# A change to a kernel

A Trainium2 kernel in raw Bass. Each change is traced through the code before it is run; then its result is given, and at the end why.

## The inputs

The reference program's inputs, by name, type and shape:

~~~text
x: float32 [32, 256, 512]
ctx_512: float32 [32, 256, 256]
L0_xattn_Wq: float32 [512, 512]
L0_xattn_bq: float32 [512]
L0_xattn_Wk: float32 [256, 512]
L0_xattn_bk: float32 [512]
L0_xattn_Wv: float32 [256, 512]
L0_xattn_bv: float32 [512]
L0_xattn_gamma: float32 [512]
L0_xattn_beta: float32 [512]
L1_xattn_Wq: float32 [512, 512]
L1_xattn_bq: float32 [512]
L1_xattn_Wk: float32 [256, 512]
L1_xattn_bk: float32 [512]
L1_xattn_Wv: float32 [256, 512]
L1_xattn_bv: float32 [512]
L1_xattn_Wo: float32 [512, 512]
L1_xattn_bo: float32 [512]
~~~

## The kernel

This version passes the check below. Parts that the changes do not touch are left out, as marked.

~~~python
from contextlib import ExitStack
import concourse.bass as bass
from concourse import mybir
F32 = mybir.dt.float32
F32R = mybir.dt.float32r
ALU = mybir.AluOpType
ACT = mybir.ActivationFunctionType
AX_X = mybir.AxisListType.X
P = 128
BANKS = 8
LOWEST = -3.4028235e38
EPS = 1e-6
# ... lines 13 to 21 left out
PREP1C = [("wvo", 0), ("u1", 0), ("wvo", 1), ("c1", 0), ("bo1", 0)]
# ... lines 23 to 52 left out
class Iteration:
    def __init__(self, pairs, known, j=None):
        self.pairs, self.known, self.j = pairs, known, j
        self.front = j is not None or known < pairs
        self.back = j is not None or known > 0
# ... lines 58 to 81 left out
def two_cross_attentions(nc, x, ctx, wq0, bq0, wk0, bk0, wv0, bv0, gamma, beta,
                         wq1, bq1, wk1, bk1, wv1, bv1, wo1, bo1, out):
    S, T, D = x.shape
    M, C = ctx.shape[1:]
# ... lines 86 to 88 left out
    RT, RM = T // P, M // P
# ... lines 90 to 95 left out
    with ExitStack() as whole:
        def sb(name, shape, dt=F32, scope=whole):
            return scope.enter_context(nc.sbuf_tensor(name, shape, dt))
# ... lines 99 to 116 left out
        bv0_b = sb("bv0_b", [P, D])
        gamma_b = sb("gamma_b", [P, D])
        beta_b = sb("beta_b", [P, D])
# ... lines 120 to 143 left out
        with ExitStack() as stage1:
            wq1_sb = sb("wq1_sb", [P, KD, D], scope=stage1)
            wqT1 = sb("wqT1", [P, KD, D], scope=stage1)
            wk1_sb = sb("wk1_sb", [P, KC, D], scope=stage1)
# ... lines 148 to 151 left out
            bo1_b = sb("bo1_b", [P, D], scope=stage1)
# ... lines 153 to 161 left out
        E1 = sb("e1", [P, 2, RT, M])
        R = sb("r", [P, J, D])
        r1s, negmx1, neg1, sum1, rinv1 = (sb(n, [P, J]) for n in ("r1s", "negmx1", "neg1", "sum1", "rinv1"))
        stats = sb("stats", [P, J, 6])
        mv = sb("mv", [P, J, 2])
        var_eps = sb("var_eps", [P, J])
        rstd, shift = sb("rstd", [P, J]), sb("shift", [P, RT])
        waited = sb("waited", [P, 2])
        minus_half = sb("minus_half", [P, J])
        filled = [sem(f"filled{b}") for b in range(BANKS)]
        emptied = [sem(f"emptied{b}") for b in range(BANKS)]
        x_loaded = [sem("x_even_loaded"), sem("x_odd_loaded")]
        ctx_loaded = sem("ctx_loaded")
        last_stored = sem("last_stored")
        ROWS = 4
        rows_in_or_stored = sem("rows_in_or_stored")
        wq0_loaded = [sem(f"wq0_block{k}_loaded") for k in range(KD)]
        wk0_loaded = [sem(f"wk0_block{c}_loaded") for c in range(KC)]
        loaded = {n: sem(f"{n}_loaded") for n in
                  ("wv0", "rows0", "bk1", "cols", "wq1", "wk1", "wv1", "wo1")}
        ident_ready, consts_ready, zeroed = sem("ident_ready"), sem("consts_ready"), sem("zeroed")
        wv0_hi, wv0_ready, gscale_ready = sem("wv0_rounded"), sem("wv0_ready"), sem("gscale_ready")
        dots_ready, u_ready, c_ready = sem("dots_ready"), sem("u_ready"), sem("c_ready")
        betaq_products, betaq_ready = sem("betaq_products"), sem("betaq_ready")
        bq1_complete, bq1_loaded = sem("bq1_complete"), sem("bq1_loaded")
        bvwo_ready, beta_added = sem("bvwo_ready"), sem("beta_added_to_bo")
        prep_hi, first_hi = sem("prep_hi"), sem("first_weights_hi")
        hi = {n: sem(f"{n}_hi_ready") for n in ("xT", "cT", "cn", "y", "w", "wc", "nT", "y1", "pt", "pc")}
        cn_lo, w_lo_added = sem("cn_lo_ready"), sem("w_lo_added")
        r0_written, rb_loaded = sem("r0_rows_written"), sem("rb_loaded")
        r0_ready, r0s_ready, exp0_ready = sem("r0_ready"), sem("r0s_ready"), sem("exp0_ready")
        xprod_ready, r1s_ready = sem("xprod_ready"), sem("r1s_ready")
        neg0_ready, rinv0_ready = sem("neg0_ready"), sem("rinv0_ready")
        bias_ready, x_biased = sem("bias_ready"), sem("x_biased")
        stats_ready, mv_ready = sem("stats_ready"), sem("mv_ready")
        var_ready, rstd_ready, n_ready = sem("var_ready"), sem("rstd_ready"), sem("n_ready")
        shift_ready = sem("shift_ready")
        prod_ready, r1_ready = sem("prod_ready"), sem("r1_ready")
        negmx1_ready, neg1_ready, rinv1_ready = sem("negmx1_ready"), sem("neg1_ready"), sem("rinv1_ready")
        scaled_ready, resid_ready = sem("scaled_ready"), sem("resid_ready")
        block = whole.enter_context(nc.Block())
        def at(tile):
            return psum[BANK[tile]]
        def wait_filled(eng, it, name, k=0):
            eng.wait_ge(filled[BANK[name, k]], it.fill((name, k)))
        def wait_emptied(eng, it, name, k=0):
            eng.wait_ge(emptied[BANK[name, k]], it.fill((name, k)))
        before_last = Iteration(PAIRS, PAIRS - 1)
        def probs0(b, mt):
            return at(("s0", b))[:, mt * T:(mt + 1) * T]
        def residual_of(it):
            return XN[1 - before_last.parity] if it.last else R
        def run(eng, iteration):
            iteration(Iteration(PAIRS, 0))
            with eng.Fori(0, (PAIRS - 2) // 2) as j:
                iteration(Iteration(PAIRS, 1, j))
                iteration(Iteration(PAIRS, 2, j))
            iteration(Iteration(PAIRS, PAIRS - 1))
            iteration(Iteration(PAIRS, PAIRS))
        @block.sync
        def _(sp):
            def known_early(it, value):
                if it.j is not None:
                    sp.compute_val(value)
                return value
            def rows_of(t, start):
                return t[bass.ds(start, J * P), :].rearrange("(j p) d -> p j d", p=P)
            def by_partition(v):
                return v.rearrange("(k p) -> p k", p=P)
            sp.dma_start(wq0_sb[:, 0, :], wq0[0:P, :]).then_inc(wq0_loaded[0], 16)
            for c in range(KC):
                sp.dma_start(wk0_sb[:, c, :], wk0[c * P:(c + 1) * P, :]).then_inc(wk0_loaded[c], 16)
            for k in range(1, KD):
                sp.dma_start(wq0_sb[:, k, :], wq0[k * P:(k + 1) * P, :]).then_inc(wq0_loaded[k], 16)
            for t, v in ((bq0_b, bq0), (bk0_b, bk0)):
                sp.dma_start(t[:], v.partition_broadcast(P)).then_inc(loaded["rows0"], 16)
# ... lines 238 to 254 stand in the diff
                    sp.wait_ge(rb_loaded, spread_before)
                sp.dma_start(r0_rows.rearrange("(p j) -> p j", p=P), r0s[:]).then_inc(r0_written, 16)
            def spread_r0(written, biased):
                sp.wait_ge(r0_written, written)
                sp.wait_ge(x_biased, biased)
                sp.dma_start(RB[:], r0_rows.partition_broadcast(P)).then_inc(rb_loaded, 16)
            def iteration(it):
                if it.more:
                    r0_made = known_early(it, it.times(1, 2))
                    r0_spread = known_early(it, it.times(16, 0)) if it.back else None
                    r0_in_rows = known_early(it, it.times(16, 16))
                    rb_free = known_early(it, it.times(J, J))
                    upcoming = known_early(it, it.times(J * P, J * P))
                    cT_filled = known_early(it, it.fill(("cT", KC - 1)))
                    cn_cut = known_early(it, it.times(1, 1))
                if it.back and not it.last:
                    finished = known_early(it, it.times(J * P, -J * P))
                    n_made = known_early(it, it.times(J, 0))
                    out_made = [known_early(it, it.fill(("out", j))) for j in range(J)]
                if it.more:
                    if it.back:
                        sp.wait_ge(n_ready, n_made)
                    sp.dma_start(XN[1 - it.parity][:], rows_of(x_rows, upcoming))\
                        .then_inc(x_loaded[1 - it.parity], 16)
                    if not it.back:
                        sp.dma_start(wo1_sb[:], wo1.rearrange("(k p) e -> p k e", p=P)).then_inc(loaded["wo1"], 16)
                    sp.wait_ge(filled[BANK["cT", KC - 1]], cT_filled)
                    sp.wait_ge(cn_lo, cn_cut)
                    sp.dma_start(ctxn[:], rows_of(ctx_rows, upcoming)).then_inc(ctx_loaded, 16)
                    write_r0(r0_made, r0_spread)
                    spread_r0(r0_in_rows, rb_free)
                if it.back and not it.before_last and not it.last:
                    for j in range(J):
                        sp.wait_ge(emptied[BANK["out", j]], out_made[j])
                    sp.dma_start(rows_of(out_rows, finished), R[:]).then_inc(rows_in_or_stored, 16)
                if it.last:
                    for j in range(J):
                        wait_emptied(sp, *((it, "late", j) if j in LATE else (before_last, "out", j)))
                    sp.dma_start(rows_of(out_rows, (PAIRS - 2) * J * P), R[:]).then_inc(rows_in_or_stored, 16)
                    for j in range(J - 1):
                        wait_emptied(sp, it, "out", j)
                        start = ((PAIRS - 1) * J + j) * P
                        sp.dma_start(out_rows[start:start + P, :], residual_of(it)[:, j, :]).then_inc(last_stored, 16)
                    start = (PAIRS * J - 1) * P
                    for tile, cols in ((("out", J - 1), slice(0, D // 2)), (("end", 0), slice(D // 2, D))):
                        wait_emptied(sp, it, *tile)
                        sp.dma_start(out_rows[start:start + P, cols], residual_of(it)[:, J - 1, cols])\
                            .then_inc(last_stored, 16)
            run(sp, iteration)
            sp.wait_ge(rows_in_or_stored, 16 * (ROWS + PAIRS - 1))
            sp.wait_ge(last_stored, 16 * (J + 1))
        @block.tensor
        def _(pe):
            def begin(it, name, k=0):
                n = it.fill((name, k))
                if it.j is not None or n > 1:
                    pe.wait_ge(emptied[BANK[name, k]], n - 1)
                return at((name, k))
            def end(mm, name, k=0):
                mm.then_inc(filled[BANK[name, k]], 1)
            def passes(w, m):
                return ((w[0], m[0]), (w[0], m[1]), (w[1], m[0]))
            def product(dst, terms, last=True, first=True):
                for n, (w, m) in enumerate(terms):
                    mm = pe.matmul(dst, w, m, start=first and n == 0, stop=last and n == len(terms) - 1)
                return mm
            def transposes(it, name, k, blocks):
                dst = begin(it, name, k)
                for n, src in enumerate(blocks):
                    mm = pe.transpose(dst[:, n * P:(n + 1) * P], src, ident[:])
                end(mm, name, k)
            def weight_product(it, k):
                dst = begin(it, "wqk1", k)
                end(product(dst[:, 0:C + 1], [(wqT1[:, e, k * P:(k + 1) * P], wkT1[:, e, 0:C + 1]) for e in range(KD)]),
# ... lines 329 to 390 left out
            def prepare1a(it):
                pe.wait_ge(loaded["wq1"], 16)
                for e in range(KD):
                    transposes(it, "wqT1", e, [wq1_sb[:, k, e * P:(e + 1) * P] for k in range(KD)])
                transpose_kv(it, "wkT1", wk1_sb, loaded["wk1"])
                transpose_kv(it, "wvT1", wv1_sb, loaded["wv1"])
            def prepare1b(it):
# ... lines 398 to 401 left out
                pe.wait_ge(loaded["bk1"], 16)
                for k in range(KD):
                    weight_product(it, k)
            def prepare1c(it):
                for g in range(2):
                    wait_emptied(pe, it, "wvT1", g)
                pe.wait_ge(loaded["wo1"], 16)
# ... lines 409 to 419 left out
                dst = begin(it, "bo1")
                end(product(dst[:], [(ones_r[:].bitcast(F32), bvwo[:, 0, :])]), "bo1")
# ... lines 422 to 464 left out
            def scores1(it):
# ... lines 466 to 471 left out
                for b in range(2):
                    dst = begin(it, "s1", b)
                    for tt in range(RT):
# ... lines 475 to 508 left out
            def transpose_probs(it, b):
                wait_emptied(pe, it, "s1", b)
                transposes(it, "pt", b, [E1[:, b, tt, mt * P:(mt + 1) * P] for mt in range(RM) for tt in range(RT)])
            def apply(it, name, j, source, left, right):
                b, tt = divmod(j, RT)
# ... lines 514 to 520 left out
            def late_half(it, j, ct):
                b, tt = divmod(j, RT)
# ... lines 523 to 535 left out
            def last_output(it):
                j = J - 1
                b, tt = divmod(j, RT)
# ... lines 539 to 545 left out
            def iteration(it):
                begin_it = it.j is None and it.known == 0
                if begin_it:
                    prepare0(it)
                if it.front:
                    transpose_inputs(it)
                    project(it, "y", "xT", WQK[0], XT)
                if begin_it:
# ... lines 554 to 559 left out
                if begin_it:
# ... lines 561 to 563 left out
                elif it.front:
                    scores0(it)
                if begin_it:
# ... lines 567 to 572 left out
                if it.front:
# ... lines 574 to 580 left out
                if it.front:
                    if begin_it:
# ... lines 583 to 593 left out
                for b in range(2):
                    if it.front and not it.before_last:
# ... lines 596 to 599 left out
                if begin_it:
# ... lines 601 to 613 left out
        def _(act):
# ... lines 615 to 658 left out
            def cut_v0(it):
                act.wait_ge(loaded["wv0"], 16)
# ... lines 661 to 666 left out
            def bv_wo(it, blocks):
                act.wait_ge(loaded["wo1"], 16)
                act.wait_ge(loaded["cols"], 16 * 2)
# ... lines 670 to 703 left out
            def softmax1(it):
                for b in range(2):
                    for tt in range(RT):
                        q = b * RT + tt
# ... lines 708 to 711 left out
            def bias_of_rows(it, j):
                wait_emptied(act, it, "rs")
                act.activation(bias[j], bv0_b[:], ACT.Copy, scale=rs[:, j:j + 1]).then_inc(bias_ready, 1)
            def normalise_first_rows(it):
# ... lines 716 to 718 left out
                for j in range(RT):
# ... lines 720 to 739 left out
            def iteration(it):
                begin_it = it.j is None and it.known == 0
                if begin_it:
                    prepare0(it)
                if it.front:
# ... lines 745 to 750 left out
                    if begin_it:
# ... lines 752 to 755 left out
                if begin_it:
                    act.wait_ge(c_ready, 1)
                if it.front:
                    for c in range(KC):
                        round_bank(it, "y", c, Y[0][:, c, :], bias=ccol[0][:, c:c + 1])
                if begin_it:
# ... lines 762 to 766 left out
                if begin_it:
# ... lines 768 to 771 left out
                if it.front:
                    exponentials0(it)
                    weights0(it)
                if begin_it:
                    act.wait_ge(rows_in_or_stored, 16 * ROWS)
# ... lines 777 to 780 left out
                if it.front and not begin_it:
# ... lines 782 to 794 left out
                            normalise_first_rows(it)
                if it.more and it.back:
                    next_row_terms0(it)
                if it.front and it.back and not it.before_last:
                    row_terms(it, (0, 1), 0)
            run(act, iteration)
        @block.vector
        def _(dve):
            counted = {"prep": 0, "dots": 0}
            def low(it, name, k, dst, high, bias=None, per=0, back=0):
                dve.wait_ge(hi[name], it.times(per, k + 1 - back * per))
                src = at((name, k))[:]
                if bias is not None:
                    i = dve.scalar_tensor_tensor(dst, src, bias, high.bitcast(F32), ALU.add, ALU.subtract)
                else:
                    i = dve.tensor_tensor(dst, src, high.bitcast(F32), ALU.subtract)
                i.then_inc(emptied[BANK[name, k]], 1)
            def low_weights(it, name, k, parts, bank_parts, scales):
                counted["prep"] += len(parts)
                dve.wait_ge(prep_hi, counted["prep"])
                for (high, lo), src, scale in zip(parts, bank_parts, scales):
                    i = dve.scalar_tensor_tensor(lo, src, scale, high.bitcast(F32), ALU.mult, ALU.subtract)
                i.then_inc(emptied[BANK[name, k]], 1)
            def low_wqk(it, L, scale_of, pairs_of_blocks=range(KD // 2)):
                for g in pairs_of_blocks:
                    bank = at((f"wqk{L}", g))
                    low_weights(it, f"wqk{L}", g, [[h[:, 2 * g + n, :] for h in WQK[L]] for n in range(2)],
                                [bank[:, n * C:(n + 1) * C] for n in range(2)],
                                [scale_of(2 * g + n) for n in range(2)])
            def dot(dst, a, b, scratch, part=None):
                n = counted["dots"]
                counted["dots"] += 1
                if n >= J:
                    dve.wait_ge(dots_ready, n - J + 1)
                i = dve.tensor_tensor_reduce(scratch[:, n % J if part is None else part, :], a, b, 1.0, 0.0, ALU.mult, ALU.add, dst)
                i.then_inc(dots_ready, 1)
            def dots_done():
                dve.wait_ge(dots_ready, counted["dots"])
            def wq_bk(L, wq, bk, blocks):
                for k in blocks:
                    dot(dots[L][:, k:k + 1], wq[:, k, :], bk[:], N)
            def wk_bq(L, wk, bq, bk, scratch):
                for c in range(KC):
                    dot(dots[L][:, KD + c:KD + c + 1], wk[:, c, :], bq[:], scratch)
                dot(dots[L][:, KD + KC:], bk[:], bq[:], scratch)
                dots_done()
                dve.tensor_scalar(ccol[L], dots[L][:, KD:], SCALE, None, ALU.mult).then_inc(c_ready, 1)
            def prepare0(it):
                def cut_wq0(k):
                    dve.wait_ge(first_hi, k + 3 if k else 1)
                    part = slice(k * P, (k + 1) * P)
                    dve.tensor_tensor(WQT0[1][:, :, part], at(("wqT0", k))[:].rearrange("p (e d) -> p e d", e=KD),
                                      WQT0[0][:, :, part].bitcast(F32), ALU.subtract)\
                       .then_inc(emptied[BANK["wqT0", k]], 1)
                cut_wq0(0)
                for g in range(2):
                    dve.wait_ge(first_hi, 2 + g)
                    dve.tensor_tensor(WKT0[1][:, 2 * g:2 * g + 2, :],
                                      at(("wkT0", g))[:].rearrange("p (k c) -> p k c", c=C),
                                      WKT0[0][:, 2 * g:2 * g + 2, :].bitcast(F32), ALU.subtract)\
                       .then_inc(emptied[BANK["wkT0", g]], 1)
                for k in range(1, KD):
                    cut_wq0(k)
                dve.wait_ge(loaded["rows0"], 16 * 2)
                for c in range(KC):
                    dve.wait_ge(wk0_loaded[c], 16)
                wk_bq(0, wk0_sb, bq0_b, bk0_b, N)
                low_wqk(it, 0, lambda k: SCALE)
            def row_terms0(it):
                for k in range(KD):
                    dve.wait_ge(wq0_loaded[k], 16)
                wq_bk(0, wq0_sb, bk0_b, range(KD))
                dots_done()
                dve.tensor_scalar(terms[0][:, :KD], dots[0][:, :KD], SCALE, None, ALU.mult).then_inc(u_ready, 1)
# ... lines 869 to 874 stand in the diff
                dve.wait_ge(wv0_hi, 1)
                dve.tensor_tensor(WV0[1][:], wv0_sb[:], WV0[0][:].bitcast(F32), ALU.subtract).then_inc(wv0_ready, 1)
            def prepare1b(it, g):
                for k in (2 * g, 2 * g + 1):
                    bank, scale = at(("wqk1", k)), gscale[:, k:k + 1]
                    dve.wait_ge(prep_hi, counted["prep"] + 1)
                    dve.tensor_scalar(terms[1][:, k:k + 1], bank[:, C:C + 1], scale, None, ALU.mult).then_inc(u_ready, 1)
                    low_weights(it, "wqk1", k, [[h[:, k, :] for h in WQK[1]]], [bank[:, 0:C]], [scale])
            def complete_bq1():
                dve.wait_ge(betaq_ready, KD)
                dve.wait_ge(bq1_loaded, 16)
                dve.tensor_tensor(betaq[:], bq1_col[:], betaq[:], ALU.add).then_inc(bq1_complete, 1)
            def column_terms1(it):
                wait_filled(dve, it, "c1")
                bank = at(("c1", 0))
                for c in range(KC):
                    q = slice(c * P, (c + 1) * P)
                    dve.tensor_tensor_reduce(E0[:, 0, 0, q], bank[:, q], ident[:], SCALE, 0.0,
                                             ALU.mult, ALU.add, ccol[1][:, c:c + 1])
                dve.tensor_scalar(ccol[1][:, KC:KC + 1], bank[:, C:C + 1], SCALE, None, ALU.mult)\
                   .then_inc(emptied[BANK["c1", 0]], 1)
            def finish_beta(it):
                dve.wait_ge(beta_added, 1)
                wait_filled(dve, it, "bo1")
                dve.tensor_tensor(beta_b[:], at(("bo1", 0))[:], bo1_b[:], ALU.add)\
                   .then_inc(emptied[BANK["bo1", 0]], 1)
            def low_wvo(it, c):
                low_weights(it, "wvo", c, [[h[:, c, :] for h in WVO]], [at(("wvo", c))[:]], [1.0])
            def first_row_terms0():
                dve.wait_ge(x_loaded[0], 16)
                wait_emptied(dve, Iteration(PAIRS, 0), "u0")
                for j in range(J):
                    if j:
                        dve.wait_ge(r0_ready, j)
                    dve.tensor_tensor_reduce(RB[:], XN[0][:, j, :], u_b[0][:], 1.0, 0.0, ALU.mult,
                                             ALU.add, r0[:, j:j + 1]).then_inc(r0_ready, 1)
                dve.wait_ge(r0_ready, J)
                dve.tensor_scalar(r0s[:], r0[:], ccol[0][:, KC:KC + 1], None, ALU.add).then_inc(r0s_ready, 1)
            def maxima0(it):
                begin_it = it.j is None and it.known == 0
                row_term = RB[:].rearrange("q (j p) -> q j p" if begin_it else "q (p j) -> q j p", j=J)
                for b in range(2):
                    if b == 0:
                        if begin_it:
                            wait_emptied(dve, it, "rb")
                        else:
                            dve.wait_ge(rb_loaded, it.times(16, 0))
                    wait_filled(dve, it, "s0", b)
                    dve.memset(waited[:, b:b + 1], 0.0)
                    for mt in range(RM):
                        q = b * RM + mt
                        i = dve.tensor_tensor_reduce(E0[:, b, mt, :].rearrange("q (j p) -> q j p", p=P),
                                                     probs0(b, mt).rearrange("q (j p) -> q j p", p=P),
                                                     row_term[:, b * RT:(b + 1) * RT, :], -1.0, -LOWEST, ALU.add, ALU.min,
                                                     neg0[:, q:q + 1])
                    i.then_inc(neg0_ready, 1)
            def maxima1(it):
                dve.wait_ge(r1s_ready, it.times(1, 0))
                for b in range(2):
                    wait_filled(dve, it, "s1", b)
                    q = slice(b * RT, (b + 1) * RT)
                    dve.tensor_reduce(negmx1[:, q], at(("s1", b))[:].rearrange("p (t m) -> p t m", t=RT), AX_X,
                                      ALU.max, negate=True).then_inc(negmx1_ready, 1)
                    dve.wait_ge(negmx1_ready, it.times(2, b - 1))
                    for q in range(b * RT, (b + 1) * RT):
                        dve.tensor_scalar(neg1[:, q:q + 1], negmx1[:, q:q + 1], r1s[:, q:q + 1], r1s[:, q:q + 1],
                                          ALU.subtract, ALU.add).then_inc(neg1_ready, 1)
            def normalise0(it):
                for b in range(2):
                    dve.wait_ge(exp0_ready, it.times(2, b + 1))
                    q = slice(b * RM, (b + 1) * RM)
                    dve.reciprocal(rinv0[:, q], sum0[:, q]).then_inc(rinv0_ready, 1)
                for b in range(2):
                    for mt in range(RM):
                        q = b * RM + mt
                        if mt == 0:
                            dve.wait_ge(hi["w"], it.times(2 * RM, (b + 1) * RM))
                        i = dve.scalar_tensor_tensor(W[1][:, b, mt, :], probs0(b, mt), rinv0[:, q:q + 1],
                                                     W[0][:, b, mt, :].bitcast(F32), ALU.mult, ALU.subtract)
                    i.then_inc(emptied[BANK["s0", b]], 1)
            def output(it, j, name="out", pair_of=None):
                wait_filled(dve, it, name, j)
                dve.wait_ge(resid_ready, (pair_of or it).times(J, j + 1 - J))
                r = residual_of(pair_of or it)
                dve.scalar_tensor_tensor(r[:, j, :], at((name, j))[:], rinv1[:, j:j + 1], r[:, j, :],
                                         ALU.mult, ALU.add).then_inc(emptied[BANK[name, j]], 1)
            def last_output(it):
                r = residual_of(it)
                for tile, cols in ((("out", J - 1), slice(0, D // 2)), (("end", 0), slice(D // 2, D))):
                    wait_filled(dve, it, *tile)
                    dve.wait_ge(resid_ready, it.times(J, 0))
                    dve.scalar_tensor_tensor(r[:, J - 1, cols], at(tile)[:, cols], rinv1[:, J - 1:J],
                                             r[:, J - 1, cols], ALU.mult, ALU.add).then_inc(emptied[BANK[tile]], 1)
            def norm_and_output(it):
                xn = XN[it.parity]
                def add(j):
                    wait_filled(dve, it, "pr", j)
                    dve.wait_ge(x_biased, it.times(J, j + 1))
                    dve.tensor_tensor(xn[:, j, :], at(("pr", j))[:], xn[:, j, :], ALU.add)\
                       .then_inc(emptied[BANK["pr", j]], 1)
                def statistics(j):
                    wait_emptied(dve, it, "pr", j)
                    dve.bn_stats(stats[:, j, :], xn[:, j, :]).then_inc(stats_ready, 1)
                def aggregate(b):
                    for j in range(b * RT, (b + 1) * RT):
                        dve.bn_aggr(mv[:, j, :], stats[:, j, :]).then_inc(mv_ready, 1)
                    dve.wait_ge(mv_ready, it.times(J, (b + 1) * RT))
                    q = slice(b * RT, (b + 1) * RT)
                    dve.tensor_scalar(var_eps[:, q], mv[:, q, 1], EPS, None, ALU.add).then_inc(var_ready, 1)
                def normalise(j):
                    dve.wait_ge(rstd_ready, it.times(2, j // RT + 1))
                    dve.tensor_scalar(N[:, j, :], xn[:, j, :], mv[:, j, 0:1], rstd[:, j:j + 1], ALU.subtract,
                                      ALU.mult).then_inc(n_ready, 1)
                def cut_pc(b):
                    low(it, "pc", b, halves(PC[1], b), halves(PC[0], b), per=2, back=1)
                def cut_pt(b):
                    low(it, "pt", b, halves(PT[1], b), halves(PT[0], b), per=2, back=1)
                if it.front:
                    add(0)
                    statistics(0)
                    add(1)
                if it.back:
                    cut_pt(0)
                    cut_pt(1)
                    if it.last:
                        output(it, 3, "late", before_last)
                if it.front:
                    statistics(1)
                if it.back:
                    wait_emptied(dve, it, "s1", 1)
                    if it.last:
# ... lines 1006 to 1013 stand in the diff
                    statistics(2)
                if it.before_last:
                    add(3)
                    dve.wait_ge(rstd_ready, it.times(2, 1))
                    dve.scalar_tensor_tensor(shift[:], mv[:, 0:RT, 0], -1.0, rstd[:, 0:RT], ALU.mult,
                                             ALU.mult).then_inc(shift_ready, 1)
                    statistics(3)
                    dve.wait_ge(stats_ready, it.times(J, J))
                    aggregate(1)
                if it.back:
                    cut_pc(0)
                if it.front:
                    if it.back:
                        wait_filled(dve, it, "nT", KD - 1)
                        dve.wait_ge(scaled_ready, it.times(J, 0))
                    if not it.before_last:
                        normalise(0)
                        normalise(1)
                if it.before_last:
# ... lines 1033 to 1038 stand in the diff
                    statistics(3)
                if it.back:
                    cut_pc(1)
                if it.back:
                    dve.wait_ge(rinv1_ready, it.times(1, 0))
                    output(it, 0)
                    if it.front and not it.before_last:
                        dve.wait_ge(stats_ready, it.times(J, J))
                    if not it.before_last:
                        output(it, 1)
                if it.front and not it.before_last:
                    if not it.back:
                        dve.wait_ge(stats_ready, it.times(J, J))
                    aggregate(1)
                if not it.back:
                    low_wvo(it, 1)
                    column_terms1(it)
                if it.back and not it.before_last:
                    output(it, 2)
                if it.front and not it.before_last:
                    normalise(2)
                    normalise(3)
                if it.last:
                    last_output(it)
                elif it.back and not it.before_last:
                    output(it, 3)
                if not it.back:
                    finish_beta(it)
            def halves(t, b):
                return t[:, b].rearrange("p k t -> p (k t)")
            def iteration(it):
                begin_it = it.j is None and it.known == 0
                if begin_it:
                    prepare0(it)
                if it.front:
                    for k in range(KD):
                        low(it, "xT", k, XT[1][:, k, :], XT[0][:, k, :], per=KD)
                    for c in range(KC):
                        low(it, "cT", c, CT[it.parity][1][:, c, :], CT[it.parity][0][:, c, :], per=KC)
                    if begin_it:
                        row_terms0(it)
                    for c in range(KC):
                        low(it, "y", c, Y[1][:, c, :], Y[0][:, c, :], bias=ccol[0][:, c:c + 1], per=KC)
                    if begin_it:
                        first_row_terms0()
                if begin_it:
                    prepare1a(it)
                    dve.wait_ge(hi["cn"], 1)
                    dve.tensor_tensor(CN[0][1][:], ctxn[:], CN[0][0][:].bitcast(F32), ALU.subtract).then_inc(cn_lo, 1)
                    cut_v0(it)
                if it.back:
                    for k in range(KD):
                        low(it, "nT", k, NT[1][:, k, :], NT[0][:, k, :], per=KD, back=1)
                if it.last:
                    output(it, 1, "late", before_last)
                if it.front:
                    maxima0(it)
# ... lines 1096 to 1101 stand in the diff
                        low(it, "y1", c, Y1[1][:, c, :], Y1[0][:, c, :], bias=ccol[1][:, c:c + 1], per=KC, back=1)
                if it.front:
                    wait_filled(dve, it, "rs")
                    for j in range(J):
                        q = slice(j * P, (j + 1) * P)
                        i = dve.tensor_tensor_reduce(halves(E0, 0)[:, q], at(("rs", 0))[:, q], ident[:], 1.0, 0.0,
                                                     ALU.mult, ALU.add, rs[:, j:j + 1])
                    i.then_inc(emptied[BANK["rs", 0]], 1)
                    if begin_it:
                        prepare1b(it, 1)
                    for b in range(1 if begin_it else 0, 2):
                        low(it, "wc", b, halves(WC[1], b), halves(WC[0], b), per=2)
                if it.back:
                    maxima1(it)
                if it.last:
                    output(it, 2, "late", before_last)
                norm_and_output(it)
            run(dve, iteration)
        @block.gpsimd
        def _(pool):
            pool.memset(ones_r[:].bitcast(F32), 1.0).then_inc(consts_ready, 1)
            pool.memset(ident[:], 0.0).then_inc(ident_ready, 1)
            pool.wait_ge(ident_ready, 1)
            pool.affine_select(out=ident[:], in_=ident[:], compare_op=ALU.not_equal, fill=1.0, base=0,
                               pattern=[[-1, P]], channel_multiplier=1).then_inc(ident_ready, 1)
            pool.memset(minus_half[:], -0.5).then_inc(consts_ready, 1)
            pool.wait_ge(consts_ready, 2)
            def cut_ctx(it):
                pool.wait_ge(hi["cn"], it.times(1, 1))
                pool.tensor_tensor(CN[it.parity][1][:], ctxn[:], CN[it.parity][0][:].bitcast(F32), ALU.subtract)\
                    .then_inc(cn_lo, 1)
            def beta_products():
                pool.wait_ge(rows_in_or_stored, 16 * ROWS)
                pool.wait_ge(dots_ready, KD + KC + 1)
                for e in range(KD):
                    wait_emptied(pool, Iteration(PAIRS, 0), "wqT1", e)
                    pool.tensor_tensor(N[:, e, :], wqT1[:, e, :], beta_b[:], ALU.mult).then_inc(betaq_products, 1)
            def bv_wo_sum(half):
                pool.wait_ge(bvwo_ready, KD + 2 - half)
                pool.tensor_tensor(bvwo[:, 0:half, :], bvwo[:, 0:half, :], bvwo[:, half:2 * half, :],
                                   ALU.add).then_inc(bvwo_ready, 1)
            def rstd_of(it, b):
                pool.wait_ge(var_ready, it.times(2, b + 1))
                q = slice(b * RT, (b + 1) * RT)
                pool.tensor_tensor(rstd[:, q], var_eps[:, q], minus_half[:, q], ALU.pow).then_inc(rstd_ready, 1)
            def row_products(it, blocks, back):
                for j in blocks:
                    pool.wait_ge(n_ready, it.times(J, max(j, blocks[-1]) + 1 - back * J))
                    if j >= 2:
                        pool.wait_ge(r1_ready, it.times(J, j - 1 - back * J))
                    pool.tensor_tensor(prod[j % 2][:], N[:, j, :], u_b[1][:], ALU.mult).then_inc(prod_ready, 1)
            def next_column_products(it, blocks=range(J)):
                if it.j is None and it.known == 0:
                    wait_emptied(pool, it, "u0")
                wait_filled(pool, it, "y", KC - 1)
                pool.wait_ge(x_loaded[1 - it.parity], it.next_loads())
                for j in blocks:
                    pool.tensor_tensor(xprod[:, j, :], XN[1 - it.parity][:, j, :], u_b[0][:], ALU.mult)\
                        .then_inc(xprod_ready, 1)
            def add_w_lo(it):
                wait_emptied(pool, it, "s0", 1)
                pool.tensor_tensor(w_lo_sum.rearrange("p (b t) -> p b t", b=2), W[1][:, :, 0, :].bitcast(F32),
                                   W[1][:, :, 1, :].bitcast(F32), ALU.add).then_inc(w_lo_added, 1)
            def add_bias(it):
                xn = XN[it.parity]
                for j in range(J):
                    pool.wait_ge(bias_ready, it.times(J, j + 1))
                    pool.tensor_tensor(xn[:, j, :], bias[j], xn[:, j, :], ALU.add).then_inc(x_biased, 1)
            def scale_n(it):
                if not it.last:
                    pool.wait_ge(rows_in_or_stored, it.times(16, 16 * (ROWS - 1)))
                r = residual_of(it)
                for j in range(J):
                    pool.wait_ge(n_ready, it.times(J, j + 1 - J))
                    pool.tensor_tensor(r[:, j, :], N[:, j, :], gamma_b[:], ALU.mult).then_inc(scaled_ready, 1)
            def add_beta(it, blocks):
                r = residual_of(it)
                for j in blocks:
                    pool.wait_ge(scaled_ready, it.times(J, j + 1 - J))
                    pool.tensor_tensor(r[:, j, :], r[:, j, :], beta_b[:], ALU.add).then_inc(resid_ready, 1)
            def iteration(it):
                begin_it = it.j is None and it.known == 0
                if it.back:
                    row_products(it, range(J) if it.last else (2, 3), 1)
                if begin_it:
                    pool.wait_ge(wv0_ready, 1)
                elif it.front:
                    cut_ctx(it)
                if begin_it:
                    beta_products()
                if it.back:
                    scale_n(it)
                if it.more and not begin_it:
                    next_column_products(it)
                if it.front:
                    add_w_lo(it)
                if begin_it:
                    next_column_products(it, range(J))
                if it.back:
                    add_beta(it, range(J))
                if it.front:
                    add_bias(it)
                if it.front:
# ... lines 1205 to 1217 stand in the diff
                    iteration(it)
                    wait_emptied(pool, it, "bo1")
                else:
                    iteration(it)
            run(pool, guarded)
_INS = ['x', 'ctx_512', 'L0_xattn_Wq', 'L0_xattn_bq', 'L0_xattn_Wk', 'L0_xattn_bk', 'L0_xattn_Wv', 'L0_xattn_bv',
        'L0_xattn_gamma', 'L0_xattn_beta', 'L1_xattn_Wq', 'L1_xattn_bq', 'L1_xattn_Wk', 'L1_xattn_bk',
        'L1_xattn_Wv', 'L1_xattn_bv', 'L1_xattn_Wo', 'L1_xattn_bo']
def kernel(**inputs):
    import numpy as _np
    import concourse.bacc as _bacc
    from concourse import mybir as _mybir
    from concourse.bass_utils import run_bass_kernel_spmd as _run
    nc = _bacc.Bacc("TRN2", target_bir_lowering=False, num_devices=1)
    arrays, args = {}, []
    for name in _INS:
        a = _np.ascontiguousarray(inputs[name])
        arrays[f"in_{name}_dram"] = a
        args.append(nc.dram_tensor(f"in_{name}_dram", a.shape, _mybir.dt.from_np(a.dtype), kind="ExternalInput").ap())
    args.append(nc.dram_tensor("out_0_dram", inputs['x'].shape, _mybir.dt.float32, kind="ExternalOutput").ap())
    two_cross_attentions(nc, *args)
    r = _run(nc, [arrays], core_ids=[0])
    return r.results[0]["out_0_dram"]
~~~

## The check

Each version is built for the chip and then run in the instruction-level simulator with its race detector on. The run must end, and the outputs must be finite and agree with the reference within bounds. A version can fail by a data race, a semaphore race, a deadlock, NaN or inf, wrong values, a read of memory that it has not written, or a refusal by the build. The simulator fills memory that was never written with NaN and refuses most reads of bytes that still belong to an earlier tile. The race detector takes semaphore waits and drains, with what follows from them, as order. Queue order serves between TensorE's matmuls and transposes, except in the row-tile case below; on another engine it does not order a compute instruction's write after an earlier compute instruction's read, whatever the distance. It also counts as data races, when nothing orders them, two engines on one PSUM bank and 32-partition quadrant, reads included; two matmuls from different row tiles of one tiling mode into one bank and quadrant; and two Pool instructions in which different Q7 cores both read or both write the same 16 partitions, the cores being counted from each operand's start partition. A wait on an engine's compute instruction covers its earlier compute instructions. Most reads of SBUF or PSUM bytes last written under another tensor's name are refused, padding included.

## Change 1, to the kernel above

~~~diff
--- before.py
+++ after.py
@@ -238,17 +238,17 @@
             sp.dma_start(XN[0][:], rows_of(x_rows, 0)).then_inc(x_loaded[0], 16)
             sp.dma_start(ctxn[:], rows_of(ctx_rows, 0)).then_inc(ctx_loaded, 16)
             sp.dma_start(wv0_sb[:], wv0.rearrange("(k p) e -> p k e", p=P)).then_inc(loaded["wv0"], 16)
-            for t, v in ((bv0_b, bv0), (gamma_b, gamma), (beta_b, beta), (bo1_b, bo1)):
-                sp.dma_start(t[:], v.partition_broadcast(P)).then_inc(rows_in_or_stored, 16)
             sp.dma_start(wq1_sb[:], wq1.rearrange("(k p) e -> p k e", p=P)).then_inc(loaded["wq1"], 16)
+            sp.dma_start(wk1_sb[:], wk1.rearrange("(k p) e -> p k e", p=P)).then_inc(loaded["wk1"], 16)
             with nc.allow_non_contiguous_dma("two vectors, one element per partition"):
                 for t, v in ((gamma_col, gamma), (bv1_col, bv1)):
                     sp.dma_start(t[:], by_partition(v)).then_inc(loaded["cols"], 16)
-            sp.dma_start(wk1_sb[:], wk1.rearrange("(k p) e -> p k e", p=P)).then_inc(loaded["wk1"], 16)
             sp.dma_start(wv1_sb[:], wv1.rearrange("(k p) e -> p k e", p=P)).then_inc(loaded["wv1"], 16)
             with nc.allow_non_contiguous_dma("two vectors, one element per partition"):
                 sp.dma_start(wkT1[:, :, C], by_partition(bk1)).then_inc(loaded["bk1"], 16)
                 sp.dma_start(bq1_col[:], by_partition(bq1)).then_inc(bq1_loaded, 16)
+            for t, v in ((bv0_b, bv0), (gamma_b, gamma), (beta_b, beta), (bo1_b, bo1)):
+                sp.dma_start(t[:], v.partition_broadcast(P)).then_inc(rows_in_or_stored, 16)
             def write_r0(ready, spread_before):
                 sp.wait_ge(r0s_ready, ready)
                 if spread_before is not None:
@@ -869,6 +869,7 @@
             def prepare1a(it):
                 dve.wait_ge(loaded["cols"], 16 * 2)
                 dve.tensor_scalar(gscale[:], gamma_col[:], SCALE, None, ALU.mult).then_inc(gscale_ready, 1)
+            def add_beta_to_bo1():
                 dve.wait_ge(rows_in_or_stored, 16 * ROWS)
                 dve.tensor_tensor(bo1_b[:], bo1_b[:], beta_b[:], ALU.add).then_inc(beta_added, 1)
             def cut_v0(it):
@@ -1006,8 +1007,11 @@
                         wait_emptied(dve, it, "late", 3)
                     dve.reciprocal(rinv1[:], sum1[:]).then_inc(rinv1_ready, 1)
                 if not it.back:
-                    complete_bq1()
-                if it.front:
+                    dve.wait_ge(stats_ready, RT)
+                    aggregate(0)
+                    add(2)
+                    statistics(2)
+                elif it.front:
                     dve.wait_ge(stats_ready, it.times(J, RT))
                     add(2)
                     aggregate(0)
@@ -1033,6 +1037,8 @@
                     normalise(2)
                     normalise(3)
                 elif it.front:
+                    if not it.back:
+                        complete_bq1()
                     add(3)
                     if not it.back:
                         low_wvo(it, 0)
@@ -1096,6 +1102,7 @@
                     normalise0(it)
                 if begin_it:
                     prepare1b(it, 0)
+                    add_beta_to_bo1()
                     low(it, "wc", 0, halves(WC[1], 0), halves(WC[0], 0), per=2)
                 if it.back:
                     for c in range(KC):
@@ -1205,13 +1212,12 @@
                     rstd_of(it, 0)
                     if begin_it:
                         bv_wo_sum(2)
+                        bv_wo_sum(1)
                         rstd_of(it, 1)
                         wait_emptied(pool, it, "u1")
                     if not it.before_last:
                         row_products(it, (0, 1), 0)
-                    if begin_it:
-                        bv_wo_sum(1)
-                    else:
+                    if not begin_it:
                         rstd_of(it, 1)
             def guarded(it):
                 if it.j is None and it.known == 0:
~~~

### Trace

1. Hunks in order.
- H1 (sync): the four row broadcasts on `rows_in_or_stored` move to the end of the preamble loads, and the `wk1_sb` load moves ahead of the `cols` loads.
- H2 (vector): the `bo1_b + beta_b` add (`beta_added`) is split out of `prepare1a` as `add_beta_to_bo1`.
- H3 (vector, first iteration): `complete_bq1()` is removed, and the order becomes wait `stats_ready`, `aggregate(0)`, `add(2)`, `statistics(2)`. Touches `mv`, `var_eps`, `var_ready`, bank `pr` 2.
- H4 (vector): `complete_bq1()` goes before `add(3)` in the first iteration. Touches `betaq`, `betaq_ready`, `bq1_loaded`, `bq1_complete`.
- H5 (vector): `add_beta_to_bo1()` is called after `prepare1b(it, 0)`.
- H6 (pool): `bv_wo_sum(1)` moves directly after `bv_wo_sum(2)`. Touches `bvwo`, `bvwo_ready`.

2. H1, counts. Each load keeps its own semaphore and amount. `rows_in_or_stored` still takes 4 × 16 = 64 before any store. Can a store fill the count early? The first store needs `it.back` and waits on `emptied[BANK["out", j]]`. Those outputs follow `resid_ready`, which follows the pool's wait in `beta_products` at `16 * ROWS`. So 64 is reached by the four rows alone. No wait sits among the preamble DMAs, so reordering them cannot block.

3. H1, readers of the late rows.
- `bv0_b`: read by `bias_of_rows`. The scalar queue has `act.wait_ge(rows_in_or_stored, 16 * ROWS)` after `weights0(it)` in the first iteration. The call sites of `bias_of_rows` are left out, but it waits on `rs`, which the vector engine empties later than `normalise0`.
- `beta_b`, `gamma_b` on the pool: `beta_products` waits for 64 and comes before `scale_n` and `add_beta`.
- `bo1_b`, `beta_b` on the vector engine: `add_beta_to_bo1` carries the wait.

Every printed reader still waits for 64.

4. H2 and H5, the moved wait. The wait at 64 leaves `prepare1a`. Between the old and new positions run the `CN` cut, `cut_v0`, `maxima0`, `normalise0` and `prepare1b(it, 0)`. None of these names `bv0_b`, `gamma_b`, `beta_b` or `bo1_b`. Did another engine gain this order through a vector increment? The scalar engine and the pool have their own waits, from step 3. `wv0_ready` no longer implies the rows, but the pool waits for them directly in the next call. `beta_added` is consumed in `finish_beta` by `dve.wait_ge(beta_added, 1)`, at the end of the same iteration, after the new position.

5. The overwrite of `beta_b` in `finish_beta` against its readers. The vector read in `add_beta_to_bo1` is covered by the `beta_added` wait. The pool read in `beta_products` leads to `betaq_products`, then `betaq_ready` (producer left out), then `complete_bq1`'s wait at `KD`. After H4 that wait still precedes `finish_beta` in vector order. The order holds.

6. H3, first trip. Four blocks `0..3` are used, so J = 4 and RT = 2. `statistics(0)` and `statistics(1)` bring `stats_ready` to 2, and `dve.wait_ge(stats_ready, RT)` waits for 2. That equals the old `it.times(J, RT)` at trip 0, and only those two increments have been issued by then. `aggregate(0)` reads `stats[:, 0:2]`, waits `mv_ready` at 2, and raises `var_ready` to 1. `add(2)` waits `pr` 2 filled and `x_biased` ≥ 3. `statistics(2)` waits `wait_emptied(dve, it, "pr", 2)`, which is the increment of `add(2)` itself, so the read-after-write is guarded. `stats_ready` becomes 3, then 4 after `statistics(3)`. Middle trips take the `elif it.front` branch with the old body. The last trip has `back` true and `front` false and takes neither branch. Increments per trip are unchanged.

7. H4: does the dropped `complete_bq1` wait leave `normalise(0)` and `normalise(1)` unordered? In trip 0 these write `N[:, 0]` and `N[:, 1]`. Earlier, the pool wrote `N[:, e, :]` in `beta_products`, and the producer of `betaq_ready` consumes those products. Before the change, `dve.wait_ge(betaq_ready, KD)` came ahead of both writes. Now it comes after them, since H4 sits in the `elif it.front` that follows `normalise(0)` and `normalise(1)`. This is the serious suspicion.

8. Pool writes to `N`. `normalise(0)` waits `rstd_ready` ≥ 1, raised by `rstd_of(it, 0)`, which comes after `beta_products` on the pool queue. A wait on an engine's compute instruction covers its earlier compute instructions, so the pool's writes are ordered before the vector writes.

9. The reader of the products. The printed vector code has no wait on `betaq_products` and no increment of `betaq_ready`, and neither does the pool code. `betaq[:]` is added to `bq1_col[:]`, one value per partition and block, so each product row is summed along the free axis. That points to the scalar engine, in lines left out. What orders that engine's reads before `normalise(0)`? `add(0)` waits `x_biased` ≥ 1. `add_bias` waits `bias_ready`, raised by the scalar `bias_of_rows`. If the sums precede `bias_of_rows` on the scalar queue, the chain covers them. If they follow it, the sums race with `normalise(0)`. The scalar iteration shows a `begin_it` section with the wait at 64, but what follows it is left out, and the printed lines do not decide this.

10. What the printed lines give. `add(2)` needs `x_biased` ≥ 3, so three `bias_of_rows` instructions complete before `normalise(0)`. These wait on `rs` emptied, late in the trip, while `beta_products` is early on the pool queue. Separately, the later `complete_bq1` can only remove a stall on `betaq_ready`. The printed lines neither establish nor exclude the race.

11. H4, deadlock. `bq1_complete` now follows `add(2)` and `normalise(1)`. These need `pr` 0 to 2 filled, `x_biased` and `rstd_ready` ≥ 1. `PREP1C` lists `wvo` 0, `u1`, `wvo` 1, `c1`, `bo1`, and the vector engine drains `c1` in `column_terms1` after `add(3)`. `complete_bq1` precedes `add(3)`, and before the change it preceded `add(2)`. A cycle needs a consumer of `bq1_complete` ahead of `pr` 2 on its queue. Those tensor lines are left out. `rstd_of(it, 0)` itself waits for `var_ready` ≥ 1, stands behind `add_bias` on the pool queue and precedes the `bvwo` sums, so it likely adds no cycle.

12. H6, counts. `bv_wo_sum(2)` waits `bvwo_ready` ≥ KD and raises it to KD + 1. `bv_wo_sum(1)` waits KD + 2 − 1 = KD + 1, which is exactly that increment, so the neighbouring pool instructions are ordered by a semaphore. The Trainium skill, GPSIMD Engine Reference, states that consecutive Pool instructions are no barrier between cores, and this wait supplies one. All operands are in SBUF over the full partition range. `rstd_of(it, 1)` follows, writing `rstd`, a different tensor. The final `bvwo_ready` value KD + 2 arrives earlier, and it no longer comes after `row_products` or the `u1` wait. The `bo1` product reads only `ones_r` and `bvwo`. Its bank reuse is guarded by `begin(it, "bo1")`.

13. Weighing. No new buffer, operand form or count appears. Steps 2 to 6, 8 and 12 close on printed waits. Two points stay open on omitted lines. The first is the write of `N[:, 0:2]` in `normalise` against the reader of the beta products. The second is a cycle through `bq1_complete`. The riskiest access is the `N` write. The chain that can close it is `dve.wait_ge(x_biased, it.times(J, j + 1))` through `bias_ready`, and it closes only if the sums precede `bias_of_rows`. No fault is certain from the printed lines, so the forecast is a narrow pass, with a data race on `N` as the leading alternative.

Verdict before the run: it passes the check (chance of passing: 57 in 100).

### Result

The version failed with a data race.

~~~text
RaceCondition: Single-core race (core 0)
WRITE(n) without proper synchronization with prior op WRITE(n) which is Activation instruction #53, but this WRITE is only synchronized with Activation instructions through #48.
Prior Instruction I-1824 : ACT Activation wait:S[betaq_products]>=1 out=[dt.float32@n_set:[[2048, 128], [1, 512]], dt.float32@betaq_set:[[4, 128], [1, 1]]] in=[dt.float32@n_set:[[2048, 128], [1, 512]], 0, 1, 0] func=ActivationFunctionType.Copy  update:S[betaq_ready]++1
Current Instruction I-2360 : DVE TensorScalarPtr wait:S[rstd_ready]>=1 out=[dt.float32@n_set:[[2048, 128], [1, 512]]] in=[dt.float32@x_even_set:[[2048, 128], [1, 512]], dt.float32@mv_set:[[8, 128], [1, 1]], dt.float32@rstd_set:[[4, 128], [1, 1]]] op0=AluOpType.subtract reverse0=False op1=AluOpType.mult reverse1=False apply_transpose=False is_tensor_scalar_addr=False is_scalar_tensor_tensor=False is_tensor_tensor_scan=False negate_second_output=False  update:S[n_ready]++1
~~~

## Trying a fix

Steps 7 and 9 name this race: vector I-2360, `normalise(0)`, writes `n` beside Activation #53 (I-1824), which also writes it, while order reaches only #48. H4 put the `betaq_ready` wait too late. `normalise(0)` needs that wait at `KD` first; `complete_bq1` can stay.

~~~diff
--- before.py
+++ after.py
@@ -1031,4 +1031,6 @@
                         wait_filled(dve, it, "nT", KD - 1)
                         dve.wait_ge(scaled_ready, it.times(J, 0))
+                    else:
+                        dve.wait_ge(betaq_ready, KD)
                     if not it.before_last:
                         normalise(0)
~~~

The first trip now waits for all `KD` sums before `normalise(0)` and `normalise(1)`; blocks 2 and 3 follow on the same queue. No count changes. The kernel before the change waited for the same value even earlier, so a cycle through the sums is unlikely. What remains is a fault that the race hid: the moved `bv_wo_sum(1)` may meet an unseen order. A pass is the likelier end. Chance of passing: 82 in 100.

The patched version passed the check.

The run confirms that the race on `n` is cured and that no second fault was hidden, with the later `complete_bq1()` and the moved `bv_wo_sum(1)` kept; the patched version was not run on a chip. "`normalise(0)` needs that wait at `KD` first" asks too much: its block needs the first sum, as the message's wait at `betaq_products` ≥ 1 indicates, and `normalise(1)`, by inference from the left-out loop of sums, the second. The patch gives up the overlap of both writes with the remaining sums. No other printed place needs mending.

## Why change 1 failed

The rule comes from the check's statement: semaphore waits and drains, with what follows from them, order two engines. In the kernel before the change `complete_bq1()`, with its wait on `betaq_ready`, stood ahead of both writes to `N`.

A chip is exposed too. The Trainium skill, Trainium Architecture — The Big Picture, states that engines run independently and that unsynchronised access to shared memory is a real hazard. The copy could sum normalised rows into `betaq`, or put products back over them (not run).

The trace in hindsight. Step 7 named the fault and step 9 the engine. Steps 10 and 13 then let it go: "The printed lines neither establish nor exclude the race" and "the forecast is a narrow pass". The pass needed the scalar sums to precede `bias_of_rows`, which no printed line gives. The printed code did show that the vector wait on `betaq_ready` now follows `normalise(0)` and `normalise(1)`, with no printed replacement, and that weighed for a race. Step 10's "early on the pool queue" places the pool's products, not the scalar sums. Its claim that the later `complete_bq1` "can only remove a stall on `betaq_ready`" is false: the move also removed the order between the scalar copy and the write to `N`.

Step 9 called the scalar instruction a reader; the message shows it also writes `n`. Step 10 counted three `bias_of_rows` through `add(2)`; `rstd_of(it, 0)` follows all of `add_bias`, so `rstd_ready` ≥ 1 covers four, and even that chain stopped short of the copy. Step 13's claim that steps 2 to 6 "close on printed waits" is too strong: step 3 rests on left-out call sites of `bias_of_rows`, and step 5 on the left-out producer of `betaq_ready`.

Step 11's possible cycle through `bq1_complete` did not appear: the patched version keeps `complete_bq1()` after `normalise(1)`, and its run ends.

To carry over. When a helper that holds a wait moves later on its queue, check every access it now follows against other engines' accesses to the same bytes, scratch use included, wherever one of the two writes, and in PSUM against other engines' accesses to the same bank and 32-partition quadrant, reads included. If the moved wait was the only visible order and the substitute chain depends on an unconfirmed position in another queue, count the pair as unordered until that position is confirmed.
